# A change to a kernel

A Trainium2 kernel in raw Bass. Each change is traced through the code before it is run; then its result is given, and at the end why.

## The inputs

From the reference program:

~~~python
kernel_name = 'mk_macaron_d2_jaxref_r8_9ac717'
~~~

The reference program's inputs, by name, type and shape:

~~~text
L0_attn_x: float32 [1, 2048, 128]
L0_attn_Wq: float32 [128, 128]
L0_attn_bq: float32 [128]
L0_attn_Wk: float32 [128, 128]
L0_attn_bk: float32 [128]
L0_attn_Wv: float32 [128, 128]
L0_attn_bv: float32 [128]
L0_attn_Wo: float32 [128, 128]
L0_attn_bo: float32 [128]
L0_attn_qk_scale: float32 [1, 1, 1, 1]
L0_ffn_gate_W: float32 [8, 128]
L0_ffn_expert_W: float32 [8, 128, 128]
L0_ffn_out_W: float32 [128, 128]
L1_attn_Wqkv: float32 [384, 128]
L1_attn_bqkv: float32 [384]
L1_attn_Wout: float32 [128, 128]
L1_attn_bout: float32 [128]
L1_ffn_group_centroids: float32 [8, 128]
L1_ffn_expert_centroids: float32 [32, 128]
L1_ffn_bias: float32 [32]
L1_ffn_wg: float32 [32, 128, 256]
L1_ffn_wu: float32 [32, 128, 256]
L1_ffn_wd: float32 [32, 256, 128]
L1_ffn_sg: float32 [128, 256]
L1_ffn_su: float32 [128, 256]
L1_ffn_sd: float32 [256, 128]
~~~

## The kernel

This version passes the check below. Parts that the changes do not touch are left out, as marked.

~~~python
from contextlib import ExitStack
from collections import namedtuple
import numpy as np
import concourse.bass as bass
from concourse import mybir
F32 = mybir.dt.float32
BF16 = mybir.dt.bfloat16
I32 = mybir.dt.int32
U32 = mybir.dt.uint32
ALU = mybir.AluOpType
ACT = mybir.ActivationFunctionType
AX = mybir.AxisListType
P = 128
NTOK = 2048
NT = NTOK // P
CH = 512
NCH = NTOK // CH
TPC = CH // P
LN_EPS = 1e-5
E0 = 8
TOP_P = 0.3
NH = 16
HD = P // NH
QUADS = NH // 4
ITERS = QUADS * NCH
VW = HD + 1
PRING = 8
ACC, SIDE = 6, 7
PERIOD = QUADS * NT
RSLOT = 3
STEPS = 2 * NT
ZW = 1088
NORM_EPS = 1e-6
RUNS_K = ((0, 3), (0, 2), (0, 1))
RUNS_Q = ((0, 3), (1, 3), (2, 3))
SHIFT_ROW = 6 * HD
Q_ROWS = SHIFT_ROW + 2
BOUND_MAX = 40.0
MAX_STEPS = ITERS * 4 * TPC
NE = 32
NG = 8
TOPG = NG // 2
TOPK = 4
HID = 256
CAP = int(NTOK / NE * TOPK * 1.25)
RT = (CAP + P - 1) // P
BUF = RT * P
ROWS = NE * BUF
TAIL = CAP - (RT - 1) * P
RING = 4
GT = 2
NORMS = (0, 1, 4)
FAR = float(2 * ROWS)
PW = P + 2 * TOPK
C_ID, C_G, C_U, C_ONE, C_SUM, C_SPREAD = 0, 128, 256, 384, 512, 544
C_I8 = C_SPREAD + NCH * P
C_I32 = C_I8 + NG
C_BASE = C_I32 + NE
C_RES = C_BASE + NE
C_DEST = C_RES + NT
C_ROW = C_DEST + NT * TOPK
C_END = C_ROW + RT
S_PERM, S_ROT, S_PAD = 0, 128, 256
S_END = S_PAD + QUADS * P
def row_of(h, d):
    return 4 * HD * (h // 4) + 4 * d + h % 4
# ... lines 67 to 97 left out
def build(nc, a, consts_d, setup_d, cos_d, sin_d, out, stages=6):
    ctx = ExitStack()
    assert stages > 0
    with ctx:
        def sb(name, shape, dt=F32):
            return ctx.enter_context(nc.sbuf_tensor(name, shape, dt))
        def sem(name):
            return ctx.enter_context(nc.semaphore(name))
        def sems(prefix, names):
            return namedtuple(prefix, names)(*[sem(f"{prefix}_{n}") for n in names.split()])
        X = sb("X", [P, NT, P])
        XNT = sb("XNT", [P, NTOK])
        Kt = sb("Kt", [P, NH // 2, NTOK], BF16)
        Qt = sb("Qt", [P, ITERS, 2, CH], BF16)
        Z = sb("Z", [P, ZW])
        RA = sb("RA", [P, 8192])
        RB = sb("RB", [P, 8192])
        V = sb("V", [P, NT, P])
        raw0 = V[:, NT - 10:NT - 8, :]
        raw = V[:, NT - 8:NT, :]
        CST = sb("CST", [P, C_END])
# ... lines 119 to 137 left out
        PS = ctx.enter_context(nc.psum_tensor("PS", [P, 8, CH], F32))
        RA16 = RA[:, :].bitcast(BF16)
        KP = RA16[:, 0:3 * NTOK].rearrange("p (s n) -> p s n", s=3)
        QP = RA16[:, 3 * NTOK:6 * NTOK].rearrange("p (s n) -> p s n", s=3)
        SHB = RA16[:, 6 * NTOK:7 * NTOK]
        MX = RA[:, 0:MAX_STEPS]
        MXT = RA16[:, 2 * MAX_STEPS:3 * MAX_STEPS].rearrange("p (a n) -> p a n", a=2)
        o = 3 * NTOK // 2
        COS, SIN = RA[:, o:o + NTOK], RA[:, o + NTOK:o + 2 * NTOK]
        AT = RA[:, 2 * NTOK:3 * NTOK].rearrange("p (q n) -> p q n", q=QUADS)
        wq_, wk_, t1_, t2_ = (RB[:, i * NTOK:(i + 1) * NTOK] for i in range(4))
        PR = RB[:, :].rearrange("p (s n) -> p s n", s=PRING)
        VQ = sb("VQ", [P, NT, NH, VW])
        WRING = sb("WRING", [P, RING, HID * 3])
        ws = sb("ws", [P, 2, HID])
        wsd = sb("wsd", [P, 2, P])
        ROOT = sb("ROOT", [P, 3, TPC])
        FF = sb("FF", [P, 3, TPC * E0])
        XNA = RB[:, 3 * NTOK:4 * NTOK].rearrange("p (t d) -> p t d", t=NT)
        RS = sb("RS", [P, CH])
        XNW = RA[:, 0:NT * PW].rearrange("p (t d) -> p t d", t=NT)
        XN = XNW[:, :, 0:P]
        GB = RB[:, :].rearrange("p (j d) -> p j d", j=NT * TOPK)
        o = NT * PW
        OH = RA[:, o:o + TOPK * TPC * NE]
# ... lines 163 to 165 left out
        XNC = RA[:, o:o + CH].rearrange("p (t d) -> p t d", t=TPC)
        assert o + CH <= 2 * NTOK
        SH = RA[:, 2 * NTOK:4 * NTOK].rearrange("p (k n) -> p k n", k=2)
        WR = V[:, :, :].rearrange("p a b -> p (a b)")
        o = 0
        XET = RB[:, o:o + 2 * CAP].rearrange("p (b n) -> p b n", b=2)
        o += 2 * CAP
        XE = RB[:, o:o + RING * RT * PW].rearrange("p (r c d) -> p r c d", r=RING, c=RT)
        o += RING * RT * PW
        HT = RB[:, o:o + 4 * CAP].rearrange("p (b k n) -> p b k n", b=2, k=2)
        o += 4 * CAP
        SIL = RB[:, o:o + 2 * CAP].rearrange("p (k n) -> p k n", k=2)
        o += 2 * CAP
        OB = RB[:, o:o + 2 * BUF].rearrange("p (b c d) -> p b c d", b=2, c=RT)
        assert o + 2 * BUF <= 4 * NTOK
        S40 = WR[:, 0:NT * (NG + NE)].rearrange("p (t e) -> p t e", t=NT)
        MSK = WR[:, 640:1152]
        POS = WR[:, 1152:1664]
        ESC = WR[:, 1664:1664 + P].rearrange("p (t g) -> p t g", t=NT)
# ... lines 185 to 194 left out
        UNUSED = WR[:, 1792:1792 + NE * RT]
        HITS = WR[:, 1888:1888 + NE * RT]
        HIT = sb("HIT", [P, RT, TOPK])
        DST = sb("DST", [P, 2, RT])
        DI = sb("DI", [P, 2, RT], U32)
        XD = nc.dram_tensor("expert_rows", (ROWS, PW), F32, kind="Internal").ap()
        YD = nc.dram_tensor("weighted_terms", (NTOK * TOPK, P), F32, kind="Internal").ap()
        ident = CST[:, C_ID:C_ID + P]
        CS = RB[:, 0:S_END]
        G = CST[:, C_G:C_G + P]
# ... lines 205 to 215 left out
        SET = sems("setup", "mm1 cp1 mm2 cp2 centroid_roots squares unit_centroids centroids_turned zero ones onesrow fill")
        NS = sems("n", "var std normalised in_psum turned")
        FS = sems("f", "gates shifted exps products banks_free")
        DS = sems("d", "out_projected normed in_psum turned logits members counted slots")
        SF = sems("sf", "normed in_psum turned")
        HS = sems("sh", "hidden silu down added")
        AS = {i: sems(f"a{i}", "projected squared banks_free squares head_sums roots spread unit high "
# ... lines 223 to 225 left out
        MS = {i: sems(f"m{i}", "rows_taken summed "
# ... lines 227 to 230 left out
        SK = sem("sk")
        SQ = [sem(f"sq{b}") for b in range(2)]
        LQ = [sem(f"lq{q}") for q in range(QUADS)]
        LX = [sem(f"lx{r}") for r in range(RING)]
        LW = [sem(f"lw{r}") for r in range(RING)]
        SO = [sem(f"so{b}") for b in range(2)]
        GA = [sem(f"ga{g}") for g in range(NT // GT)]
# ... lines 238 to 265 left out
        FIRST_IN = 16 * len(first_loads)
        ALL_IN = 16 * len(loads)
        KD = nc.dram_tensor("k_parts", (QUADS, SHIFT_ROW, 4, NTOK), BF16, kind="Internal").ap()
        QD = nc.dram_tensor("q_parts", (QUADS, Q_ROWS, 4, NTOK), BF16, kind="Internal").ap()
        MD = nc.dram_tensor("maxima", (MAX_STEPS, P), BF16, kind="Internal").ap()
        def attention_loads(eng, s, k_done, before):
            def write(q, parts, dram, runs, done):
                row = 0
                for lo, hi in runs:
                    n = hi - lo
                    eng.dma_start(dram[q, row:row + HD * n].rearrange("(s d) j n -> (d j) s n", s=n),
                                  parts[32 * q:32 * q + 32, lo:hi, :]).then_inc(done, 16)
                    row += HD * n
            def write_q(q):
                write(q, QP, QD, RUNS_Q, SQ[q % 2])
                eng.dma_start(QD[q, SHIFT_ROW], SHB[32 * q:32 * q + 4, :]).then_inc(SQ[q % 2], 16)
            def read_k(q):
                for j in range(4):
                    r0 = 64 * (j % 2)
                    eng.dma_start(Kt[r0:r0 + SHIFT_ROW, 2 * q + j // 2, :], KD[q, :, j, :]).then_inc(LQ[q], 16)
            def read_q(q):
                eng.wait_ge(SQ[q % 2], 64 * (q // 2 + 1) + 128 * before)
                for j in range(4):
                    r0 = 64 * (j % 2)
                    eng.dma_start(Qt[r0:r0 + Q_ROWS, NCH * q:NCH * q + NCH, j // 2, :],
                                  QD[q, :, j, :].rearrange("r (c n) -> r c n", c=NCH)).then_inc(LQ[q], 16)
# ... lines 292 to 306 left out
        QUAD_LOADED = 16 * 4 * 2
        def bound_is_large(eng, s):
            eng.wait_ge(s.flag, 2)
            return eng.value_load(flag[0:1, 0:1], min_val=0, max_val=1) > 0
        def maximum_loads(eng, s):
            with eng.If(bound_is_large(eng, s)):
                eng.wait_ge(s.maxima, MAX_STEPS + 3)
                eng.dma_start(MD.rearrange("(a r) p -> r a p", a=2), MXT).then_inc(s.maxima_in_qt, 16)
                eng.wait_ge(s.maxima_in_qt, 16)
                rows = MD.rearrange("(q c j t) p -> q j c (t p)", q=QUADS, c=NCH, j=4)
                for q in range(QUADS):
                    for j in range(4):
                        r = 64 * (j % 2) + SHIFT_ROW + 1
                        eng.dma_start(Qt[r:r + 1, NCH * q:NCH * q + NCH, j // 2, :], rows[q, j].unsqueeze(0)).then_inc(s.maxima_in_qt, 16)
                eng.wait_ge(s.maxima_in_qt, 16 * (1 + NH))
        @block.sync
        def _(sp):
            def routed_dmas(i):
# ... lines 325 to 329 left out
                def load_weights(e, r):
                    one = bass.ds(e, 1)
                    sp.dma_start(WRING[:, r, 0:HID], a["L1_ffn_wg"][one].rearrange("e d h -> d (e h)")).then_inc(LW[r], 16)
                    sp.dma_start(WRING[:, r, HID:2 * HID], a["L1_ffn_wu"][one].rearrange("e d h -> d (e h)")).then_inc(LW[r], 16)
                    sp.dma_start(WRING[:, r, 2 * HID:3 * HID].rearrange("p (k d) -> p k d", k=2),
                                 a["L1_ffn_wd"][one].rearrange("e (k p) d -> p (e k) d", p=P)).then_inc(LW[r], 16)
                def load_rows(e, r):
                    sp.dma_start(XE[:, r, :, :], XD[bass.ds(e * BUF, BUF)].rearrange("(c p) d -> p c d", p=P)
                                 ).then_inc(LX[r], 16)
                for r in range(RING):
                    load_weights(r, r)
                turns = 1 if i == 3 else 2
                sp.wait_ge(AS[i - 2 if i == 3 else i - 1].out_ready, ITERS)
                sp.wait_ge(s.scattered, 16 * NT * TOPK)
                for r in range(RING):
# ... lines 345 to 383 left out
            for i in range(stages):
                if i in AS:
                    attention_loads(sp, AS[i], *((1, 1) if i == 4 else (2, 0)))
                    maximum_loads(sp, AS[i])
                if i in MS:
                    routed_dmas(i)
# ... lines 390 to 397 left out
        def _(pool):
            nc.gpsimd.memset(Z[:, :], 0.0).then_inc(SET.zero, 1)
            nc.gpsimd.memset(SHB, 1.0).then_inc(SET.ones, 1)
            for i in range(stages):
                if i not in MS:
                    continue
                s = MS[i]
                if i == 3:
                    pool.wait_ge(SET.fill, 32)
                for j in range(NT * TOPK):
                    if j % (TPC * TOPK) == 0:
                        pool.wait_ge(DS.slots, j // (TPC * TOPK) + (1 if i == 3 else NCH + 1))
                    nc.gpsimd.indirect_dma_start(XD, bass.IndirectOffsetOnAxis(srow[:, j:j + 1], 0), XNW[:, j // TOPK, :],
                                                 None, bounds_check=ROWS - 1, oob_is_err=False).then_inc(s.scattered, 16)
                with pool.Fori(0, NE // 2) as u:
                    for b in range(2):
                        pool.wait_ge(s.destinations, 2 * u + (b + 1))
                        pool.wait_ge(s.results, 2 * u + (b + 1))
                        pool.sem_inc(s.go, 1)
                        for c in range(RT):
                            n_ = P if c < RT - 1 else TAIL
# ... lines 419 to 422 left out
        def _(dve):
            count = [0]
            def link(ins):
                count[0] += 1
                ins.then_inc(dch, 1)
                dve.wait_ge(dch, count[0])
# ... lines 429 to 457 left out
            def inverse_root(y, v):
                h, w = ROOT[:, 0, :].bitcast(I32), ROOT[:, 1, :]
                link(nc.vector.tensor_scalar(h, v.bitcast(I32), 1, None, ALU.logical_shift_right))
                link(nc.vector.tensor_scalar(y.bitcast(I32), h, -1.0, 1597463007.0, ALU.mult, ALU.add))
                for _ in range(3):
                    link(nc.vector.tensor_tensor(w, y, y, ALU.mult))
                    link(nc.vector.scalar_tensor_tensor(out=w, in0=w, scalar=-0.5, in1=v, op0=ALU.mult, op1=ALU.mult))
                    link(nc.vector.scalar_tensor_tensor(out=y, in0=w, scalar=1.5, in1=y, op0=ALU.add, op1=ALU.mult))
            def chunk_norm(c, dst, done):
                ts_ = slice(TPC * c, TPC * c + TPC)
                for t in range(TPC * c, TPC * c + TPC):
                    last = nc.vector.bn_stats(st[:, t, :], X[:, t, :])
                link(last)
                for t in range(TPC * c, TPC * c + TPC):
                    last = nc.vector.bn_aggr(mv[:, t, :], st[:, t, :])
                link(last)
                link(nc.vector.tensor_scalar(sm[:, 0, ts_], mv[:, ts_, 1], LN_EPS, None, ALU.add))
                inverse_root(sm[:, 2, ts_], sm[:, 0, ts_])
                for t in range(TPC):
                    tt = TPC * c + t
                    last = nc.vector.tensor_scalar(dst[:, t, :], X[:, tt, :], mv[:, tt, 0:1], sm[:, 2, tt:tt + 1],
                                                   ALU.subtract, ALU.mult)
                last.then_inc(done, 1)
            def ffn0(i):
# ... lines 482 to 488 left out
                nc.vector.tensor_tensor(ge, lg, sm[:, 3, :].unsqueeze(2).to_broadcast([P, NT, E0]),
                                        ALU.subtract).then_inc(s.shifted, 1)
                dve.wait_ge(s.exps, done + 1)
                link(nc.vector.tensor_reduce(sm[:, 4, :], pp, AX.X, ALU.add))
                link(nc.vector.reciprocal(sm[:, 5, :], sm[:, 4, :]))
# ... lines 494 to 514 left out
            def set_flag(s, a, b):
                nc.vector.tensor_tensor(km[:, 7:8], a, b, ALU.mult).then_inc(s.flag, 1)
                dve.wait_ge(s.flag_row, 1)
                link(nc.vector.tensor_reduce(km[0:1, 6:7], PS[0:1, 0, 0:P], AX.X, ALU.max))
                nc.vector.tensor_scalar(flag[:, :], km[0:1, 6:7], BOUND_MAX ** 2, None, ALU.is_gt).then_inc(s.flag, 1)
# ... lines 520 to 532 left out
            def attention(i):
# ... lines 534 to 557 left out
                def inverse(n):
                    z = (t1_, t2_)[n]
                    dve.wait_ge(s.roots, n + 1)
                    link(nc.vector.tensor_scalar(z[:, 0:CH], z[:, 0:CH], NORM_EPS, None, ALU.add))
                    nc.vector.reciprocal(z[:, 0:CH], z[:, 0:CH]).then_inc(s.inverse, 1)
                def unit(n):
                    w = wk_ if n < NCH else wq_
                    cs = slice(n % NCH * CH, n % NCH * CH + CH)
                    dve.wait_ge(s.spread, n + 1)
                    if n < NCH:
                        nc.vector.tensor_tensor(w[:, cs], w[:, cs], PS[:, NCH + n, :], ALU.mult).then_inc(s.unit, 1)
                    else:
                        nc.vector.scalar_tensor_tensor(out=w[:, cs], in0=w[:, cs], scalar=bcol[:, 6:7],
                                                       in1=PS[:, n - NCH, :], op0=ALU.mult, op1=ALU.mult).then_inc(s.unit, 1)
# ... lines 572 to 585 left out
                KC, QC = range(NCH), range(NCH, 2 * NCH)
# ... lines 587 to 630 left out
                for written in SQ:
                    dve.wait_ge(written, 64 * QUADS // 2 * (2 if rope else 1))
                exact_maximum(s)
                oc = s.out_steps
                def evict(it):
                    at = AT[:, it % QUADS, :]
                    dve.wait_ge(s.out_ready, it + 1)
                    nc.vector.tensor_copy(at, PS[:, ACC, :]).then_inc(s.acc_free, 1)
                    dve.wait_ge(s.acc_free, it + 2)
                    nc.vector.stream_shuffle(RS[:, :], at, [HD] * 32).then_inc(oc, 1)
                    dve.wait_ge(oc, it * 3 + 1)
                    nc.vector.reciprocal(RS[:, :], RS[:, :]).then_inc(oc, 1)
                    dve.wait_ge(oc, it * 3 + 2)
                    nc.vector.tensor_tensor(at, at, RS[:, :], ALU.mult).then_inc(oc, 1)
                for it in range(ITERS):
                    evict(it)
                    c, q = it // QUADS - 1, it % QUADS
                    if it == QUADS - 1:
                        route_setup()
                    if it % QUADS == QUADS - 1:
                        after_attention(i, it // QUADS)
                        if rope:
                            before_routing(i, it // QUADS)
                    elif c >= 0 and q == 0:
                        if rope:
                            turn_and_route(i, c)
                        else:
                            second_ffn(i, c)
                            before_routing(i, c)
                    elif c >= 0 and q == 1 and not rope:
                        turn_and_route(i, c)
                if not rope:
                    second_ffn(i, NCH - 1)
                    before_routing(i, NCH - 1)
                turn_and_route(i, NCH - 1)
            def route_setup():
                nc.vector.tensor_copy(XNW[:, :, P + TOPK:PW], CST[:, C_DEST:C_DEST + NT * TOPK].rearrange("p (t k) -> p t k", t=NT))
            def after_attention(i, c):
                done = NCH if i == 4 else 0
                xc = X[:, TPC * c:TPC * c + TPC, :]
                dve.wait_ge(DS.out_projected, done + c + 1)
                link(nc.vector.tensor_tensor(xc, xc, PS[:, SIDE, :].rearrange("p (t d) -> p t d", t=TPC), ALU.add))
                if i == 1:
                    chunk_norm(c, XNC, SF.normed)
            def second_ffn(i, c):
                ts_ = slice(TPC * c, TPC * c + TPC)
                dve.wait_ge(SF.in_psum, c + 1)
                nc.vector.tensor_copy(XNT[:, c * CH:c * CH + CH], PS[:, SIDE, :]).then_inc(SF.turned, 1)
                lg = PS[:, SIDE, 0:TPC * E0].rearrange("p (t e) -> p t e", e=E0)
                ge, pp, ov = (FF[:, k, :].rearrange("p (t e) -> p t e", e=E0) for k in range(3))
                shape = [P, TPC, E0]
                dve.wait_ge(FS.gates, c + 2)
                link(nc.vector.tensor_reduce(sm[:, 3, ts_], lg, AX.X, ALU.max))
                nc.vector.tensor_tensor(ge, lg, sm[:, 3, ts_].unsqueeze(2).to_broadcast(shape), ALU.subtract).then_inc(FS.shifted, 1)
                dve.wait_ge(FS.exps, c + 2)
                link(nc.vector.tensor_reduce(sm[:, 4, ts_], pp, AX.X, ALU.add))
                link(nc.vector.reciprocal(sm[:, 5, ts_], sm[:, 4, ts_]))
                link(nc.vector.tensor_tensor(ge, pp, sm[:, 5, ts_].unsqueeze(2).to_broadcast(shape), ALU.mult))
                link(nc.vector.tensor_scalar(ov, ge, TOP_P, None, ALU.is_gt))
                link(nc.vector.tensor_reduce(sm[:, 6, ts_], ov, AX.X, ALU.add))
                nc.vector.tensor_scalar(sm[:, 7, ts_], sm[:, 6, ts_], -0.5, 0.5 * E0, ALU.mult, ALU.add)
                link(nc.vector.scalar_tensor_tensor(out=sm[:, 4, ts_], in0=sm[:, 6, ts_], scalar=0.5,
                                                    in1=ge[:, :, 1], op0=ALU.mult, op1=ALU.mult))
                link(nc.vector.tensor_tensor(sm[:, 3, ts_], sm[:, 7, ts_], ge[:, :, 0], ALU.mult))
                for r in range(2):
                    dve.wait_ge(FS.products, NT // 2 + 2 * c + r + 1)
                    for e in range(2):
                        for k in range(2):
                            t = TPC * c + 2 * r + k
                            last = nc.vector.scalar_tensor_tensor(
                                out=X[:, t, :], in0=PS[:, SIDE, 2 * P * k + P * e:2 * P * k + P * e + P],
                                scalar=sm[:, 3 + e, t:t + 1], in1=X[:, t, :], op0=ALU.mult, op1=ALU.add)
                        if e == 0:
                            link(last)
                    last.then_inc(FS.banks_free, 1)
                dve.wait_ge(FS.banks_free, NT // 2 + 2 * c + 2)
            def before_routing(i, c):
                ts_ = slice(TPC * c, TPC * c + TPC)
                chunk_norm(c, XN[:, ts_, :], DS.normed)
                link(nc.vector.scalar_tensor_tensor(out=sm[:, 3, ts_], in0=mv[:, ts_, 1], scalar=float(P), in1=sm[:, 2, ts_],
                                                    op0=ALU.mult, op1=ALU.mult))
                link(nc.vector.tensor_tensor(sm[:, 5, ts_], sm[:, 3, ts_], sm[:, 2, ts_], ALU.mult))
                inverse_root(sm[:, 6, ts_], sm[:, 5, ts_])
                link(nc.vector.tensor_scalar(sm[:, 6, ts_], sm[:, 6, ts_], 1e12, None, ALU.min))
            def turn_and_route(i, c):
                done = NCH if i == 4 else 0
                dve.wait_ge(DS.in_psum, done + c + 1)
                nc.vector.tensor_copy(XNT[:, c * CH:c * CH + CH], PS[:, SIDE, :]).then_inc(DS.turned, 1)
                route(i, c)
            W = NG + NE
            HN = TPC
            iota8 = CST[:, C_I8:C_I8 + NG]
            iota32 = CST[:, C_I32:C_I32 + NE]
            cnt = [UNUSED[:, NE * k:NE * k + NE] for k in range(2)]
            def route(i, c):
                done = NCH if i == 4 else 0
                ts_ = slice(HN * c, HN * c + HN)
                part = slice(HN * NE * c, HN * NE * (c + 1))
                sc, tp, ix, ixf, gm = S40[:, ts_, :], top8[:, ts_, :], idx8[:, ts_, :], idxf[:, ts_, :], gmk[:, ts_, :]
                def top(values):
                    for t in range(HN):
                        last = nc.vector.max(tp[:, t, :], values[:, t, :])
                    link(last)
                    for t in range(HN):
                        last = nc.vector.max_index(ix[:, t, :], tp[:, t, :], values[:, t, :])
                    link(last)
                    link(nc.vector.tensor_copy(ixf, ix))
                def one_hot(dst, width, iota):
                    shape = [P, HN, TOPK, width]
                    link(nc.vector.tensor_tensor(dst, iota.unsqueeze(1).unsqueeze(1).to_broadcast(shape),
                                                 ixf[:, :, 0:TOPK].unsqueeze(3).to_broadcast(shape), ALU.is_equal))
                dve.wait_ge(DS.logits, done + c + 1)
                link(nc.vector.tensor_tensor(sc, PS[:, SIDE, 0:HN * W].rearrange("p (t e) -> p t e", t=HN),
                                             sm[:, 6, ts_].unsqueeze(2).to_broadcast([P, HN, W]), ALU.mult))
                top(sc[:, :, 0:NG])
                ohg = OH2[:, 0:HN * TOPG * NG].rearrange("p (t k g) -> p t k g", t=HN, k=TOPG)
                one_hot(ohg, NG, iota8)
                link(nc.vector.tensor_reduce(gm, ohg.rearrange("p t k g -> p t g k"), AX.X, ALU.add))
# ... lines 749 to 751 left out
                gb = [P, HN, NG, NE // NG]
                nc.vector.tensor_scalar(ESC[:, ts_, :], gm, -1.0, 1e9, ALU.add, ALU.mult)
                link(nc.vector.tensor_tensor(esg, esg, gm.unsqueeze(3).to_broadcast(gb), ALU.mult))
                link(nc.vector.tensor_tensor(esg, esg, ESC[:, ts_, :].unsqueeze(3).to_broadcast(gb), ALU.add))
                top(es)
                nc.vector.tensor_copy(XNW[:, ts_, P:P + TOPK], ixf[:, :, 0:TOPK])
                oh = OH.rearrange("p (t k e) -> p t k e", t=HN, k=TOPK)
                one_hot(oh, NE, iota32)
                with nc.allow_low_precision("zeros and ones"):
                    nc.vector.tensor_reduce(M16[:, part].rearrange("p (e t) -> p e t", e=NE), oh.rearrange("p t k e -> p e t k"),
                                            AX.X, ALU.add).then_inc(DS.members, 1)
                reset = OH2[:, 0:HN * NE]
                link(nc.vector.tensor_copy(reset.rearrange("p (e t) -> p e t", e=NE),
                                           CST[:, C_RES:C_RES + HN].unsqueeze(1).to_broadcast([P, NE, HN])))
                dve.wait_ge(DS.counted, done + c + 1)
                pos = POS[:, part]
                p3 = pos.rearrange("p (e t) -> p e t", e=NE)
# ... lines 769 to 786 left out
                link(nc.vector.tensor_reduce(slotf[:, tk].rearrange("p (t k) -> p t k", t=HN), oh2, AX.X, ALU.add))
                nc.vector.tensor_copy(srow[:, tk], slotf[:, tk]).then_inc(DS.slots, 1)
            def routed(i):
                s = MS[i]
                had = 0 if i == 3 else NCH
                dve.wait_ge(DS.slots, had + NCH)
                nc.vector.tensor_copy(cnt[0], cnt[1]).then_inc(s.rows_taken, 1)
                dve.wait_ge(s.rows_taken, 1)
# ... lines 795 to 800 left out
                nc.vector.tensor_tensor(g3, top8[:, :, 0:TOPK], top8[:, :, 0:1].to_broadcast([P, NT, TOPK]),
                                        ALU.subtract).then_inc(s.shifted, 1)
                dve.wait_ge(s.exps, 1)
                e3 = rtt[:, 3, 0:NT * TOPK]
                link(nc.vector.tensor_reduce(sm[:, 3, :], e3.rearrange("p (t k) -> p t k", t=NT), AX.X, ALU.add))
# ... lines 806 to 822 left out
                def take_rows(e, b):
                    dve.wait_ge(s.turned, e + 1)
                    nc.vector.tensor_copy(XET[:, b, :], PS[:, b, 0:CAP]).then_inc(s.rows_taken, 1)
                def destinations(e, r, first=False):
                    b = r % 2
                    if not first:
                        dve.wait_ge(SO[b], 16 * RT * (e // 2 + sent))
                    nc.vector.scalar_tensor_tensor(
                        out=HIT[:, :, :], in0=XE[:, r, :, P:P + TOPK], scalar=CST[:, bass.ds(C_I32 + e, 1)],
                        in1=XE[:, r, :, P + TOPK:PW], op0=ALU.is_equal, op1=ALU.mult).then_inc(s.dest_chain, 1)
                    dve.wait_ge(s.dest_chain, 2 * e + 1)
                    nc.vector.tensor_reduce(DST[:, b, :], HIT[:, :, :], AX.X, ALU.add).then_inc(s.dest_chain, 1)
                    dve.wait_ge(s.dest_chain, 2 * e + 2)
                    nc.vector.tensor_tensor(DI[:, b, :], DST[:, b, :], UNUSED[:, bass.ds(RT * e, RT)], ALU.add).then_inc(s.destinations, 1)
                sent = 0 if i == 3 else NE // 2
                def hidden(e, b, first=False):
                    for m in range(2):
                        dve.wait_ge(s.silu, e * 2 + (m + 1))
                        if not first and m == 0:
                            dve.wait_ge(s.down, e - 1)
                        nc.vector.tensor_tensor(HT[:, b, m, :], SIL[:, m, :], PS[:, 3 + 2 * m, 0:CAP],
                                                ALU.mult).then_inc(s.hidden, 1)
# ... lines 845 to 879 left out
        def _(act):
            def setup_ffn0():
                act.wait_ge(SET.mm1, 1)
                nc.scalar.copy(wt[:, 0, :], PS[:, 0, 0:P])
                nc.scalar.copy(wcat[:, 2 * P:2 * P + E0], PS[:, 0, P:P + E0]).then_inc(SET.cp1, 1)
                act.wait_ge(SET.mm2, 1)
                nc.scalar.copy(wcat[:, 0:2 * P], PS[:, 4, 0:2 * P]).then_inc(SET.cp2, 1)
            def setup_centroids():
                act.wait_ge(SET.squares, 1)
                nc.scalar.activation(cst1[:, 1:2], cst1[:, 0:1], ACT.Sqrt).then_inc(SET.centroid_roots, 1)
# ... lines 890 to 908 left out
            def deviations(i):
                if i:
                    nc.scalar.activation(km[:, 5:6], CST[:, C_ONE:C_ONE + 1], ACT.Sqrt)
                act.wait_ge(NS.var, NORMS.index(i) + 1)
                nc.scalar.activation(sm[:, 1, :], sm[:, 0, :], ACT.Sqrt).then_inc(NS.std, 1)
            def norm(i):
                s = NS
                if i:
                    deviations(i)
                for c in range(NCH):
                    act.wait_ge(s.in_psum, NCH * NORMS.index(i) + c + 1)
                    nc.scalar.copy(XNT[:, c * CH:c * CH + CH], PS[:, c, :]).then_inc(s.turned, 1)
            def ffn0(i):
                s, done = FS, 0
                act.wait_ge(s.shifted, done + 1)
                nc.scalar.activation(V[:, 1, :], V[:, 0, :], ACT.Exp).then_inc(s.exps, 1)
            def attention(i):
                s = AS[i]
                rope = i == 4
                def square(n):
                    z, w = (t1_, wk_) if n < NCH else (t2_, wq_)
                    cs = slice(n % NCH * CH, n % NCH * CH + CH)
                    act.wait_ge(s.squares, n + 1)
                    nc.scalar.activation(z[:, cs], w[:, cs], ACT.Square).then_inc(s.squared, 1)
                def high(n):
                    w, part = (wk_, KP[:, 0, :]) if n < NCH else (wq_, QP[:, 2, :])
                    cs = slice(n % NCH * CH, n % NCH * CH + CH)
                    if not rope:
                        act.wait_ge(s.unit, n + 1)
                    nc.scalar.copy(part[:, cs], w[:, cs]).then_inc(s.high, 1)
                def middle(n):
                    w, part = (wk_, KP[:, 1, :]) if n < NCH else (wq_, QP[:, 1, :])
                    cs = slice(n % NCH * CH, n % NCH * CH + CH)
                    act.wait_ge(s.rest, n + 1)
                    nc.scalar.copy(part[:, cs], w[:, cs]).then_inc(s.middle, 1)
                KC, QC = range(NCH), range(NCH, 2 * NCH)
                if rope:
                    for n in KC:
                        square(n)
# ... lines 948 to 955 left out
                    for c in range(NCH):
                        cs = slice(c * CH, c * CH + CH)
                        act.wait_ge(s.inverse, c + 1)
                        nc.scalar.activation(t1_[:, cs], t1_[:, cs], ACT.Sqrt).then_inc(s.roots, 1)
# ... lines 960 to 974 left out
                for n in range(ITERS * STEPS):
                    slot = 2 * (n % RSLOT)
                    act.wait_ge(s.scores, n + 1)
                    nc.scalar.activation(PR[:, n % PRING, :], PS[:, slot:slot + 2, :].rearrange("p a b -> p (a b)"),
                                         ACT.Exp).then_inc(s.exps, 1)
                    c, m = n // (2 * PERIOD) - 1, n % (2 * PERIOD) // 2
                    if not rope and c >= 0 and n % 2 and m == 24:
                        gate_exps(c)
                if not rope:
                    gate_exps(NCH - 1)
            def gate_exps(c):
                act.wait_ge(FS.shifted, c + 2)
                nc.scalar.activation(FF[:, 1, :], FF[:, 0, :], ACT.Exp).then_inc(FS.exps, 1)
            def routed(i):
                s = MS[i]
                act.wait_ge(s.shifted, 1)
                nc.scalar.activation(rtt[:, 3, 0:NT * TOPK], gate, ACT.Exp).then_inc(s.exps, 1)
                for st_ in range(2 * NCH):
                    c, m = st_ // 2, st_ % 2
                    act.wait_ge(s.gate_up, st_ + 1)
                    nc.scalar.activation(SH[:, m, c * CH:c * CH + CH], PS[:, 2 * m, :], ACT.Silu).then_inc(HS.silu, 1)
                def gates(e):
                    for m in range(2):
                        act.wait_ge(s.gate_up, e * 2 + (2 * NCH + m + 1))
                        nc.scalar.activation(SIL[:, m, :], PS[:, 2 + 2 * m, 0:CAP], ACT.Silu).then_inc(s.silu, 1)
                stored = 0 if i == 3 else NE // 2
                def take_out(e, b, again):
                    act.wait_ge(s.down, e + 1)
                    if again is not None:
                        act.wait_ge(SO[b], (again + stored) * (16 * RT))
                    nc.scalar.copy(OB[:, b, 0:RT - 1, :].rearrange("p c d -> p (c d)"), PS[:, 6 + b, 0:(RT - 1) * P])
                    nc.scalar.copy(OB[0:TAIL, b, RT - 1, :], PS[0:TAIL, 6 + b, (RT - 1) * P:RT * P]).then_inc(s.results, 1)
# ... lines 1007 to 1035 left out
        def _(pe):
            def setup_ffn0():
                pe.wait_ge(s_first, FIRST_IN)
                nc.tensor.transpose(PS[:, 0, 0:P], raw[:, 2, :], ident)
                nc.tensor.transpose(PS[:, 0, P:P + E0], cen2[0:E0, :], ident[0:E0, 0:E0]).then_inc(SET.mm1, 1)
                pe.wait_ge(SET.cp1, 1)
                for e in range(2):
                    last = nc.tensor.matmul(PS[:, 4, P * e:P * e + P], raw[:, e, :], wt[:, 0, :], start=True, stop=True)
                last.then_inc(SET.mm2, 1)
                pe.wait_ge(SET.cp2, 1)
# ... lines 1046 to 1063 left out
            def norm(i, XNi):
                s = NS
                k = NORMS.index(i)
                for t in range(NT):
                    pe.wait_ge(s.normalised, NT * k + t + 1)
                    last = nc.tensor.transpose(PS[:, t // TPC, P * (t % TPC):P * (t % TPC) + P], XNi[:, t, :], ident)
                    if t % TPC == TPC - 1:
                        last.then_inc(s.in_psum, 1)
# ... lines 1072 to 1087 left out
            def attention(i):
# ... lines 1089 to 1140 left out
                def scores(n):
                    it, kt, p = n // STEPS, n % STEPS // 2, n % 2
                    c, q = it // QUADS, it % QUADS
                    if c == 0 and kt == 0 and p == 0:
                        pe.wait_ge(LQ[q], loaded)
                    for side in range(2):
                        r0 = 64 * side
                        last = nc.tensor.matmul(PS[:, 2 * (n % RSLOT) + side, :],
                                                Kt[r0:r0 + Q_ROWS, 2 * q + p, P * kt:P * kt + P],
                                                Qt[r0:r0 + Q_ROWS, NCH * q + c, p, :], start=True, stop=True)
                    last.then_inc(s.scores, 1)
                def weigh(m):
                    it, kt = m // NT, m % NT
                    if kt == 0:
                        pe.wait_ge(s.acc_free, it + 1)
                    for j in range(4):
                        last = nc.tensor.matmul(PS[32 * j:32 * j + VW, ACC, :], VQ[:, kt, 4 * (it % QUADS) + j, :],
                                                PR[:, (2 * m + j // 2) % PRING, CH * (j % 2):CH * (j % 2) + CH],
                                                start=(kt == 0), stop=(kt == NT - 1), tile_position=(0, 32 * j))
                    if kt == NT - 1:
                        last.then_inc(s.out_ready, 1)
                d = DS
                done = NCH if rope else 0
                def out_projection(c, t):
                    if t == 0:
                        pe.wait_ge(s.out_steps, 3 * QUADS * (c + 1))
                        if c:
                            pe.wait_ge(d.slots, done + c)
                    for q in range(QUADS):
                        last = nc.tensor.matmul(PS[:, SIDE, P * t:P * t + P], AT[:, q, P * t:P * t + P],
                                                wo[:, 1 if rope else 0, q, :], start=(q == 0), stop=(q == QUADS - 1))
                    if t == TPC - 1:
                        last.then_inc(d.out_projected, 1)
                def ffn_turn(c):
                    pe.wait_ge(SF.normed, c + 1)
                    for t in range(TPC):
                        last = nc.tensor.transpose(PS[:, SIDE, P * t:P * t + P], XNC[:, t, :], ident)
                    last.then_inc(SF.in_psum, 1)
                def ffn_gates(c):
                    pe.wait_ge(SF.turned, c + 1)
                    for t in range(TPC):
                        last = nc.tensor.matmul(PS[:, SIDE, E0 * t:E0 * t + E0], XNT[:, c * CH + P * t:c * CH + P * t + P],
                                                wcat[:, 2 * P:], start=True, stop=True)
                    last.then_inc(FS.gates, 1)
                def ffn_products(c, half):
                    if half == 0:
                        pe.wait_ge(FS.shifted, c + 2)
                    else:
                        pe.wait_ge(FS.banks_free, NT // 2 + 2 * c + 1)
                    for k in range(2):
                        t = 2 * half + k
                        last = nc.tensor.matmul(PS[:, SIDE, 2 * P * k:2 * P * k + 2 * P],
                                                XNT[:, c * CH + P * t:c * CH + P * t + P], wcat[:, 0:2 * P],
                                                start=True, stop=True)
                    last.then_inc(FS.products, 1)
                def turn(c):
                    pe.wait_ge(d.normed, done + c + 1)
                    for t in range(TPC):
                        last = nc.tensor.transpose(PS[:, SIDE, P * t:P * t + P], XN[:, TPC * c + t, :], ident)
                    last.then_inc(d.in_psum, 1)
                def logits(c):
                    pe.wait_ge(d.turned, done + c + 1)
                    for t in range(TPC):
                        last = nc.tensor.matmul(PS[:, SIDE, (NG + NE) * t:(NG + NE) * t + NG + NE],
                                                XNT[:, c * CH + P * t:c * CH + P * t + P], r40[:, :], start=True, stop=True)
                    last.then_inc(d.logits, 1)
                def counts(c):
                    pe.wait_ge(d.members, done + c + 1)
                    n_ = NE * TPC
                    nc.tensor.matmul(PS[:, SIDE, 0:n_], U16[:, 0, :], M16[:, n_ * c:n_ * c + n_], start=True, stop=True)
                    nc.tensor.matmul(PS[:, SIDE, n_:2 * n_], U16[:, 1, :], M16[:, n_ * c:n_ * c + n_],
                                     start=True, stop=True).then_inc(d.counted, 1)
                def beside(c, k):
                    if k in (6, 8, 10, 12):
                        out_projection(c, (k - 6) // 2)
                    if rope:
                        if k == 18:
                            turn(c)
                        elif k == 24:
                            logits(c)
                        elif k == 30:
                            counts(c)
                    else:
                        if k == 17:
                            ffn_turn(c)
                        elif k == 22:
                            ffn_gates(c)
                        elif k in (25, 28):
                            ffn_products(c, (k - 25) // 3)
                        elif k == 34:
                            turn(c)
                        elif k == 39:
                            logits(c)
                        elif k == 45:
                            counts(c)
                with pe.If(bound_is_large(pe, s)):
                    pe.wait_ge(s.v_ready, NCH)
                    for l in LQ:
                        pe.wait_ge(l, loaded)
                    for u in range(ITERS):
# ... lines 1241 to 1259 left out
                for m in range(ITERS * NT):
                    n = 2 * m + RSLOT
                    pe.wait_ge(s.exps, 2 * m + 1)
                    if n < ITERS * STEPS:
                        scores(n)
                    if m:
                        weigh(m - 1)
                    if m >= PERIOD:
                        beside(m // PERIOD - 1, m % PERIOD)
                    pe.wait_ge(s.exps, 2 * m + 2)
                    if n + 1 < ITERS * STEPS:
                        scores(n + 1)
                weigh(ITERS * NT - 1)
                for k in range(PERIOD):
                    beside(NCH - 1, k)
            def routed(i):
# ... lines 1276 to 1299 left out
                before = 0 if i == 3 else NE // RING
                def turn(u, r, first):
                    b = r % 2
                    pe.wait_ge(LX[r], (u + before) * 16 + 16)
                    if not first:
                        pe.wait_ge(s.rows_taken, u * RING + r)
                    for c in range(RT):
                        n_ = P if c < RT - 1 else TAIL
                        last = nc.tensor.transpose(PS[:, b, P * c:P * c + n_], XE[0:n_, r, c, 0:P], ident[0:n_, 0:n_])
                    last.then_inc(s.turned, 1)
                def up(e, u, r, first=False):
                    b = r % 2
                    pe.wait_ge(s.rows_taken, e + 2)
                    pe.wait_ge(LW[r], (u + before) * 48 + 48)
                    for m in range(2):
                        if not first:
                            pe.wait_ge(s.hidden, e * 2 + (m - 1))
                        for k in range(2):
                            last = nc.tensor.matmul(PS[:, 2 + 2 * m + k, 0:CAP], WRING[:, r, HID * k + P * m:HID * k + P * m + P],
                                                    XET[:, b, :], start=True, stop=True)
                        last.then_inc(s.gate_up, 1)
                def down(e, r, first=False):
                    b = r % 2
                    pe.wait_ge(s.hidden, e * 2 + 2)
                    if not first:
                        pe.wait_ge(s.results, e - 1)
                    for c in range(RT):
                        n_ = P if c < RT - 1 else TAIL
                        for m in range(2):
                            last = nc.tensor.matmul(PS[0:n_, 6 + b, P * c:P * c + P], HT[:, b, m, P * c:P * c + n_],
                                                    WRING[:, r, 2 * HID + P * m:2 * HID + P * m + P],
                                                    start=(m == 0), stop=(m == 1))
                    last.then_inc(s.down, 1)
# ... lines 1333 to 1356 left out
_INS = ['L0_attn_x', 'L0_attn_Wq', 'L0_attn_bq', 'L0_attn_Wk', 'L0_attn_bk', 'L0_attn_Wv', 'L0_attn_bv', 'L0_attn_Wo',
# ... lines 1358 to 1360 left out
def kernel(**inputs):
    import concourse.bacc as bacc
    from concourse.bass_utils import run_bass_kernel_spmd
    nc = bacc.Bacc("TRN2", target_bir_lowering=False, num_devices=1)
    arrays = {f"in_{n}_dram": np.ascontiguousarray(inputs[n]) for n in _INS}
    arrays.update(zip(("consts_dram", "setup_dram", "cos_dram", "sin_dram"), constants()))
    aps = {n: nc.dram_tensor(n, v.shape, mybir.dt.from_np(v.dtype), kind="ExternalInput").ap()
           for n, v in arrays.items()}
    out = nc.dram_tensor("out_dram", (1, NTOK, P), F32, kind="ExternalOutput").ap()
    build(nc, {n: aps[f"in_{n}_dram"] for n in _INS}, aps["consts_dram"], aps["setup_dram"], aps["cos_dram"], aps["sin_dram"], out)
    r = run_bass_kernel_spmd(nc, [arrays], core_ids=[0])
    return r.results[0]["out_dram"]
~~~

## The check

Each version is built for the chip and then run in the instruction-level simulator with its race detector on. The run must end, and the outputs must be finite and agree with the reference within bounds. A version can fail by a data race, a semaphore race, a deadlock, NaN or inf, wrong values, a read of memory that it has not written, or a refusal by the build. The simulator fills memory that was never written with NaN and refuses most reads of bytes that still belong to an earlier tile.

## Change 1, to the kernel above

~~~diff
--- before.py
+++ after.py
@@ -29,6 +29,7 @@
 PERIOD = QUADS * NT
 RSLOT = 3
 STEPS = 2 * NT
+FIRST_SCATTER_FFN, FIRST_SCATTER, SCATTER_EVERY = 46, 32, 3
 ZW = 1088
 NORM_EPS = 1e-6
 RUNS_K = ((0, 3), (0, 2), (0, 1))
@@ -404,9 +405,14 @@
                 s = MS[i]
                 if i == 3:
                     pool.wait_ge(SET.fill, 32)
+                first = {3: FIRST_SCATTER_FFN, 5: FIRST_SCATTER}[i]
                 for j in range(NT * TOPK):
-                    if j % (TPC * TOPK) == 0:
-                        pool.wait_ge(DS.slots, j // (TPC * TOPK) + (1 if i == 3 else NCH + 1))
+                    c, n = j // (TPC * TOPK), j % (TPC * TOPK)
+                    if n == 0:
+                        pool.wait_ge(DS.slots, c + (1 if i == 3 else NCH + 1))
+                    if c < NCH - 1:
+                        pool.wait_ge(AS[1 if i == 3 else 4].exps,
+                                     2 * (PERIOD * (c + 1) + first + n * (SCATTER_EVERY if c < NCH - 2 else 1)))
                     nc.gpsimd.indirect_dma_start(XD, bass.IndirectOffsetOnAxis(srow[:, j:j + 1], 0), XNW[:, j // TOPK, :],
                                                  None, bounds_check=ROWS - 1, oob_is_err=False).then_inc(s.scattered, 16)
                 with pool.Fori(0, NE // 2) as u:
@@ -647,22 +653,27 @@
                     c, q = it // QUADS - 1, it % QUADS
                     if it == QUADS - 1:
                         route_setup()
-                    if it % QUADS == QUADS - 1:
-                        after_attention(i, it // QUADS)
+                    if q == QUADS - 1:
+                        after_attention(i, c + 1)
                         if rope:
-                            before_routing(i, it // QUADS)
+                            before_routing(i, c + 1)
+                            take_turned(i, c + 1)
+                        else:
+                            take_ffn_turned(c + 1)
                     elif c >= 0 and q == 0:
                         if rope:
-                            turn_and_route(i, c)
+                            route(i, c)
                         else:
-                            second_ffn(i, c)
+                            second_ffn(c)
                             before_routing(i, c)
+                            take_turned(i, c)
                     elif c >= 0 and q == 1 and not rope:
-                        turn_and_route(i, c)
+                        route(i, c)
                 if not rope:
-                    second_ffn(i, NCH - 1)
+                    second_ffn(NCH - 1)
                     before_routing(i, NCH - 1)
-                turn_and_route(i, NCH - 1)
+                    take_turned(i, NCH - 1)
+                route(i, NCH - 1)
             def route_setup():
                 nc.vector.tensor_copy(XNW[:, :, P + TOPK:PW], CST[:, C_DEST:C_DEST + NT * TOPK].rearrange("p (t k) -> p t k", t=NT))
             def after_attention(i, c):
@@ -672,10 +683,11 @@
                 link(nc.vector.tensor_tensor(xc, xc, PS[:, SIDE, :].rearrange("p (t d) -> p t d", t=TPC), ALU.add))
                 if i == 1:
                     chunk_norm(c, XNC, SF.normed)
-            def second_ffn(i, c):
-                ts_ = slice(TPC * c, TPC * c + TPC)
+            def take_ffn_turned(c):
                 dve.wait_ge(SF.in_psum, c + 1)
                 nc.vector.tensor_copy(XNT[:, c * CH:c * CH + CH], PS[:, SIDE, :]).then_inc(SF.turned, 1)
+            def second_ffn(c):
+                ts_ = slice(TPC * c, TPC * c + TPC)
                 lg = PS[:, SIDE, 0:TPC * E0].rearrange("p (t e) -> p t e", e=E0)
                 ge, pp, ov = (FF[:, k, :].rearrange("p (t e) -> p t e", e=E0) for k in range(3))
                 shape = [P, TPC, E0]
@@ -712,11 +724,10 @@
                 link(nc.vector.tensor_tensor(sm[:, 5, ts_], sm[:, 3, ts_], sm[:, 2, ts_], ALU.mult))
                 inverse_root(sm[:, 6, ts_], sm[:, 5, ts_])
                 link(nc.vector.tensor_scalar(sm[:, 6, ts_], sm[:, 6, ts_], 1e12, None, ALU.min))
-            def turn_and_route(i, c):
+            def take_turned(i, c):
                 done = NCH if i == 4 else 0
                 dve.wait_ge(DS.in_psum, done + c + 1)
                 nc.vector.tensor_copy(XNT[:, c * CH:c * CH + CH], PS[:, SIDE, :]).then_inc(DS.turned, 1)
-                route(i, c)
             W = NG + NE
             HN = TPC
             iota8 = CST[:, C_I8:C_I8 + NG]
@@ -978,7 +989,7 @@
                     nc.scalar.activation(PR[:, n % PRING, :], PS[:, slot:slot + 2, :].rearrange("p a b -> p (a b)"),
                                          ACT.Exp).then_inc(s.exps, 1)
                     c, m = n // (2 * PERIOD) - 1, n % (2 * PERIOD) // 2
-                    if not rope and c >= 0 and n % 2 and m == 24:
+                    if not rope and c >= 0 and n % 2 and m == 22:
                         gate_exps(c)
                 if not rope:
                     gate_exps(NCH - 1)
@@ -1211,27 +1222,27 @@
                     nc.tensor.matmul(PS[:, SIDE, n_:2 * n_], U16[:, 1, :], M16[:, n_ * c:n_ * c + n_],
                                      start=True, stop=True).then_inc(d.counted, 1)
                 def beside(c, k):
-                    if k in (6, 8, 10, 12):
-                        out_projection(c, (k - 6) // 2)
+                    if k in (5, 7, 9, 11):
+                        out_projection(c, (k - 5) // 2)
                     if rope:
                         if k == 18:
                             turn(c)
-                        elif k == 24:
+                        elif k == 20:
                             logits(c)
-                        elif k == 30:
+                        elif k == 28:
                             counts(c)
                     else:
-                        if k == 17:
+                        if k == 16:
                             ffn_turn(c)
-                        elif k == 22:
+                        elif k == 18:
                             ffn_gates(c)
-                        elif k in (25, 28):
-                            ffn_products(c, (k - 25) // 3)
+                        elif k in (24, 26):
+                            ffn_products(c, (k - 24) // 2)
+                        elif k == 32:
+                            turn(c)
                         elif k == 34:
-                            turn(c)
-                        elif k == 39:
                             logits(c)
-                        elif k == 45:
+                        elif k == 43:
                             counts(c)
                 with pe.If(bound_is_large(pe, s)):
                     pe.wait_ge(s.v_ready, NCH)
~~~

### Trace

1. Hunks in order.
 - Constants: adds `FIRST_SCATTER_FFN, FIRST_SCATTER, SCATTER_EVERY = 46, 32, 3`.
 - Pool: the scatters of chunks 0 to 2 gain one wait each on `AS[1].exps` or `AS[4].exps`; touches `srow`, `XNW`, `XD`.
 - DVE attention loop: the copy out of bank `SIDE` (7) is split from `second_ffn` and `turn_and_route`. For rope, `take_turned` now runs at `q == QUADS - 1`; for i=1, `take_ffn_turned` runs there and `take_turned` follows `before_routing`. Touches `XNT`, bank 7, `SF.in_psum/turned`, `DS.in_psum/turned`.
 - The `second_ffn` signature loses `i`, and its first two instructions become `take_ffn_turned`.
 - `turn_and_route` becomes `take_turned`, without `route`.
 - ACT: `gate_exps(c)` moves from m=24 to m=22.
 - PE `beside`: projections at 5,7,9,11; rope turn 18 (unchanged), logits 20, counts 28; other layer 16, 18, 24/26, 32, 34, 43.

2. Numbers. QUADS=4, NT=16, PERIOD=64, NCH=4, ITERS=16, so the PE loop runs m=0..255. Each trip does `wait_ge(s.exps, 2 * m + 1)`, `scores(2m+3)`, `weigh(m - 1)`, then `beside(m // 64 - 1, m % 64)`. `weigh(w)` with w%16=0 does `pe.wait_ge(s.acc_free, it + 1)`; with w%16=15 it increments `out_ready`. `evict(it)` waits `out_ready` it+1, increments `acc_free`, then waits for it+2. So `acc_free` is it+1 before that increment: one starting increment, from an omitted line, plus one per evict.

3. Pool waits. Do they name counts that are reached? `exps` reaches ITERS*STEPS=512. For i=3: c=0, n=0 gives 2*(64+46)=220; c=1, n=15 gives 2*(128+46+45)=438; c=2, n=15 gives 2*(192+46+15)=506. For i=5: 2*(64+32)=192, and the last is 2*(192+32+15)=478. All are below 512 and only ever rise. The printed PE and ACT attention lines wait on nothing from Pool, so Pool holds nothing up there. Chunk c's `XNW` rows and `srow` columns are not rewritten by a later chunk's slices. Closed by `if c < NCH - 1` and the totals.

4. i=1, chunk 0: can `take_ffn_turned(0)`, now before `evict(4)`, stall PE? `out_projection` starts at k=5, m=69, waiting `out_steps` 12. `evict(3)` supplies it after `out_ready` 4 from `weigh(63)` at m=64. The last projection is at k=11, m=75. `after_attention` adds, `chunk_norm` increments `SF.normed`, and `ffn_turn(0)` runs at k=16, which is m=80. DVE takes it, then `evict(4)` needs `out_ready` 5 from `weigh(79)`, also m=80. `weigh(80)` at m=81 wants `acc_free` 6, the count after `evict(4)`. PE issued the turn at m=80, one trip before it blocks, so DVE proceeds. Closed by `if k == 16: ffn_turn(c)`, with no trip to spare.

5. i=1, second move: `take_turned(0)` before `evict(5)`. `ffn_gates` at k=18 (m=82) waits `SF.turned`, already coming. `FS.shifted` follows. ACT runs `gate_exps(0)` after n=2*(64+22)+1=173. Its wait on `shifted` depends on gates at m=82, where PE needs only exps 165, so ACT has released PE that far. Products at k=24 and 26 wait `shifted` and `banks_free`; ACT has supplied the exponentials by then. `before_routing` gives `DS.normed`; `turn(0)` is at k=32, m=96. `evict(5)` needs `out_ready` 6 from `weigh(95)` at m=96, and `weigh(96)` at m=97 wants `acc_free` 7 from `evict(5)`. The turn is again issued one trip earlier. `logits` at 34 waits `DS.turned`; `counts` at k=43, m=107, waits `members` from `route(0)` after `evict(5)`. `route(0)` ends before `evict(6)`, whose `out_ready` comes at m=112, and PE's `weigh(112)` is at m=113. Closed for the first chunk; a middle chunk and c=2 have the same offsets within the period.

6. i=1, c=3: after the loop, `beside(3, k)` for k=0..63 runs with no `weigh` between. DVE order is after_attention(3), take_ffn_turned(3), second_ffn(3), before_routing, take_turned, route; PE order is 5..11, 16, 18, 24, 26, 32, 34, 43. They match. ACT calls `gate_exps(3)` after its loop. No cycle.

7. Bank 7 in i=1: `ffn_turn` writes it only after `SF.normed`, which follows the linked add that reads the projection. `ffn_gates` overwrites after `SF.turned`, products after `FS.shifted`, turn after `DS.normed`. The next chunk's projection waits `pe.wait_ge(d.slots, done + c)`. Every overwrite has its wait.

8. Rope, i=4, chunk 0: the same question as step 4. DVE after `evict(3)`, which completes around m=64, runs `after_attention(4, 0)`, satisfied by the projection at m=75. It then runs `before_routing(4, 0)`, which increments `DS.normed` to 5, and `take_turned(4, 0)`: `dve.wait_ge(DS.in_psum, done + c + 1)`, that is 4+0+1=5. The printed increments of `DS.in_psum` are `last.then_inc(d.in_psum, 1)` in `turn`; the four from i=1 give 4, so the fifth is `turn(0)` of this layer. That is under `if rope: if k == 18`, m=82.

9. What does PE need to reach m=82? At m=80 it runs `weigh(79)`, so `out_ready` becomes 5, then `beside(0, 16)`, which does nothing for rope. At m=81 it runs `weigh(80)`: w=80, it=5, kt=0, so `pe.wait_ge(s.acc_free, 6)`. The count is 1 plus evicts 0 to 3, which is 5. The sixth is `evict(4)`'s `tensor_copy` out of `ACC`. `evict(4)` stands after `take_turned(4, 0)` in the DVE program, and that is still waiting for `in_psum` 5.

10. So PE at m=81 waits for DVE's `evict(4)`, and DVE waits for PE's `turn(0)` one trip later, at m=82. Can another party break it? `DS.in_psum` is incremented by `turn` alone among printed lines. `acc_free` beyond its starting one rises only in `evict`; a second starting increment would void `evict`'s own wait for it+2. The skill pages describe each engine's own instruction stream, with PE's reordering limited to pulling weight loads ahead, so a matmul of `turn` does not pass the blocked `weigh`. The omitted parts of attention sit before these loops. The cycle holds on every schedule.

11. Was this cycle in the old order? There the rope layer ran `evict(4)` first and then `turn_and_route(i, 0)`, so `acc_free` reached 6 before the wait on `in_psum`, and k=18 was harmless. The diff moves the DVE side ahead of `evict(4)` but leaves the PE turn past k=16, while the FFN turn went from 17 to 16.

12. Remaining rope places: `logits` at 20 and `counts` at 28 come after the stalled turn and are never reached. `route(4, c)` after `evict(4)` would meet `counts` at m=92, before `evict(5)`'s m=96, so those are consistent alone.

13. Weighing: layer 1 and the Pool pacing close. In the rope attention, PE blocks in `weigh(80)` on `acc_free` 6 and DVE blocks in `take_turned` on `DS.in_psum` 5, each needing the other. It is certain on any schedule and ahead of any output, and no race was found earlier. The forecast is a hang.

Verdict before the run: it deadlocks (chance of passing: 3 in 100).

### Result

The version deadlocked.

~~~text
DeadlockException: Deadlock detected!
simulate(): machine quiescent with 64 timeline(s) still parked — deadlock:
  core 0 I-13529: parked on SemWait { wait: SyncWait { sync_type: semaphore, id: 194, ant_name: Some("a4_acc_free"), wait_mode: sem_ge_imm, wait_value: Some(6), wait_reg: None }, receive_overhead_ns: 29 }
  core 0 I-3324: parked on SemWait { wait: SyncWait { sync_type: semaphore, id: 132, ant_name: Some("d_in_psum"), wait_mode: sem_ge_imm, wait_value: Some(5), wait_reg: None }, receive_overhead_ns: 7 }
[cut]
~~~

## Trying a fix

Steps 9 and 10 found this: `a4_acc_free` wanting 6 is PE's `weigh(80)` at m=81, and `d_in_psum` wanting 5 is DVE's `take_turned(4, 0)`. A repair must issue the rope `turn` by k=16, before that wait; this keeps the early copy.

~~~diff
--- before.py
+++ after.py
@@ -1226,5 +1226,5 @@
                         out_projection(c, (k - 5) // 2)
                     if rope:
-                        if k == 18:
+                        if k == 16:
                             turn(c)
                         elif k == 20:
~~~

At m=80 PE now issues `turn(0)` after the projection at k=11; `DS.normed` needs only that projection. DVE then copies bank 7 and reaches `evict(4)` before `weigh(80)` needs it. Chunks 1 and 2 share the offsets, and chunk 3 has no `weigh` beside it. `logits` at 20 and `counts` at 28 still precede `evict(5)`. The bank order is unchanged. The remaining risk is a fault in the Pool pacing or omitted lines that the hang hid. Chance of passing: 90 in 100.

The patched version passed the check.

The run confirms that the deadlock is gone and that the patched version passes; it was not run on a chip. The patch cures the fault and gives up no part of the change, but PE meets the wait on `DS.normed` two trips sooner. "A repair must issue the rope `turn` by k=16" holds only while `take_turned` stays ahead of `evict(4)`: moving that copy behind it would also break the cycle. No run tested the Pool pacing alone.

## Why change 1 failed

The rule is each engine's program order, from the code: a wait placed ahead of a release must be met by work that the other engine issues before it waits for that release. Before the change, `evict(4)` stood ahead of the wait for the turn. The Trainium skill's page on PSUM says matmuls start and complete in program order, so a chip would hang too (not run).

The trace in hindsight. The forecast was right, and by the real cause. Steps 8 to 10 decided it, and they hold. Step 9's starting count of one rested on an increment in left-out lines, inferred from `evict`'s wait for it + 2; the parked wait agrees with it. The result also settles that no left-out line supplied the fifth `DS.in_psum` before the stall. The layer 1 cycles that steps 4 to 6 closed did not stop the run before layer 4, and the patched version, which changes the rope turn alone, passes with the rest of the change in place.

To carry over. When a consumer's wait moves ahead of the step that frees an accumulator, check that the producer issues the awaited work before its own wait that this step satisfies; here the turn had to be at k = 16 or earlier.
